# Finer output tail for the last batch, factor load split by group, and zero-padded full-height rank update for batch 1

A Trainium2 kernel in raw Bass, reviewed for correctness before it was run.

## The reference

~~~python
import numpy as np
import jax
import jax.numpy as jnp
def _softmax(x, axis=-1):
    return jax.nn.softmax(x, axis=axis)
def _gelu(x):
    return jax.nn.gelu(x, approximate=True)
def _silu(x):
    return jax.nn.silu(x)
def _sigmoid(x):
    return jax.nn.sigmoid(x)
def _layernorm(x, axis=-1, eps=1e-05):
    m = jnp.mean(x, axis=axis, keepdims=True)
    v = jnp.var(x, axis=axis, keepdims=True)
    return (x - m) / jnp.sqrt(v + eps)
def _scatter_add(tgt, idx, src, axis=0):
    return tgt.at[idx].add(src)
def _segment_sum(src, seg, n):
    return jax.ops.segment_sum(src, seg, n)
kernel_name = 'mk_cond_resid_d1_seqx_r2_cf21ce'
def setup_inputs(seed: int=0):
    np.random.seed(seed)
    _w = jnp.asarray
    def _rec_inputs():
        import jax
        import jax.numpy as jnp
        _rk = jax.random.key(seed)
        x = -0.0003929 + 0.9999 * jax.random.normal(jax.random.fold_in(_rk, 1), (32, 512, 512), jnp.float32)
        _lenS = 512 - jax.random.randint(jax.random.fold_in(_rk, 7), (32,), 0, max(1, 512 // 4) + 1, jnp.int32)
        _lenS2 = 512 - jax.random.randint(jax.random.fold_in(_rk, 8), (32,), 0, max(1, 512 // 4) + 1, jnp.int32)
        fside_Bx1x1024x16_0 = 0.00222621 + 0.99962 * jax.random.normal(jax.random.fold_in(_rk, 11), (32, 1, 512, 16), jnp.float32)
        cond_1024 = -0.00745576 + 0.997402 * jax.random.normal(jax.random.fold_in(_rk, 12), (32, 512), jnp.float32)
        return (x, fside_Bx1x1024x16_0, cond_1024)
    x, fside_Bx1x1024x16_0, cond_1024 = _rec_inputs()
    def _L0_cond_setup():
        import jax, jax.numpy as jnp
        import numpy as np
        B, F_, IN, OUT, R = (32, 256, 512, 512, 16)
        key = jax.random.key(seed)
        ks = jax.random.split(key, 6)
        x = jax.random.normal(ks[0], (B, F_, IN), dtype=jnp.float32)
        u = jax.random.normal(ks[1], (B, 1, OUT, R), dtype=jnp.float32)
        v = jax.random.normal(ks[2], (B, 1, IN, R), dtype=jnp.float32)
        b = jax.random.normal(ks[3], (B, 1, OUT), dtype=jnp.float32)
        lim = 1.0 / np.sqrt(IN)
        W = jax.random.uniform(ks[4], (OUT, IN), minval=-lim, maxval=lim, dtype=jnp.float32)
        fc_bias = jax.random.uniform(ks[5], (OUT,), minval=-lim, maxval=lim, dtype=jnp.float32)
        return {'x': x, 'u': u, 'v': v, 'b': b, 'W': W, 'fc_bias': fc_bias}
    _L0_cond_all = _L0_cond_setup()
    _L0_cond_in = {k: v for k, v in _L0_cond_all.items() if k in ('W', 'fc_bias')}
    del _L0_cond_all
    return {'x': x, 'fside_Bx1x1024x16_0': fside_Bx1x1024x16_0, 'cond_1024': cond_1024, 'L0_cond_W': _L0_cond_in['W'], 'L0_cond_fc_bias': _L0_cond_in['fc_bias']}
def reference(x, fside_Bx1x1024x16_0, cond_1024, L0_cond_W, L0_cond_fc_bias):
    import jax
    import jax.numpy as jnp
    def _L0_cond_ref(x, u, v, b, W, fc_bias):
        import jax, jax.numpy as jnp
        import numpy as np
        B, F_, IN, OUT, R = (32, 256, 512, 512, 16)
        inch = x.shape[-1]
        r = v.shape[-1]
        z1 = jnp.einsum('bfi,bir->bfr', x, v[:, 0]) / inch
        z = jnp.einsum('bfr,bor->bfo', z1, u[:, 0]) / r
        y = jnp.einsum('bfi,oi->bfo', x, W) + fc_bias + z + b
        return jax.nn.gelu(y, approximate=False)
    x = x + _L0_cond_ref(x, fside_Bx1x1024x16_0, fside_Bx1x1024x16_0, cond_1024[:, None, :], L0_cond_W, L0_cond_fc_bias)
    return x
_drawn_inputs = setup_inputs
def setup_inputs(seed=0):
    import zlib
    import numpy as np
    out = dict(_drawn_inputs(seed))
    spreads = {}
    factors = {'fside_Bx1x1024x16_0': 8.0, 'L0_cond_fc_bias': 3.98}
    for name, (base, spread) in spreads.items():
        noise = np.random.default_rng([zlib.crc32(name.encode()), seed]).standard_normal(out[name].shape)
        drawn = base * np.exp(spread * noise) if base else spread * noise
        out[name] = jnp.asarray(drawn.astype(out[name].dtype))
    for name, factor in factors.items():
        out[name] = (out[name] * factor).astype(out[name].dtype)
    return out
~~~

## The kernel before

This version passed the check below.

~~~python
from contextlib import ExitStack
import concourse.bass as bass
from concourse import mybir
P = 128
UNROLL = 4
def cond_residual_kernel(nc, x_t, x_first, w_t, factors, cond, fc_bias, out_t):
    fp32 = mybir.dt.float32
    fp32r = mybir.dt.float32r
    ALU = mybir.AluOpType
    ACT = mybir.ActivationFunctionType
    BATCHES, FEATURES, ROWS = x_t.shape
    CHUNKS = FEATURES // P
    GROUPS = BATCHES // UNROLL
    RANK = factors.shape[0] // UNROLL
    UPDATE_SCALE = 1.0 / (FEATURES * RANK)
    X_SLOTS = UNROLL
    SLOTS = 2
    TILES = 2
    TILE = P // TILES
    PART_DMAS = 5
    HALF = CHUNKS // 2
    PIECEWISE = 1
    WARM_UPS = 3
    EDGE = FEATURES // 2
    PHASES = ((0, 1), (2, 3), (1, 0), (3, 2))
    ctx = ExitStack()
    with ctx:
        def sb(name, shape, dt):
            return ctx.enter_context(nc.sbuf_tensor(name, shape, dt))
        def ps(name, shape, dt):
            return ctx.enter_context(nc.psum_tensor(name, shape, dt))
        def sem(name):
            return ctx.enter_context(nc.semaphore(name))
        base_w = sb("base_w", [P, CHUNKS, FEATURES], fp32)
        full_w = sb("full_w", [P, CHUNKS, FEATURES], fp32)
        w_high = [sb(f"w_high{s}", [P, CHUNKS, FEATURES], fp32r) for s in range(SLOTS)]
        w_low = [sb(f"w_low{s}", [P, CHUNKS, FEATURES], fp32r) for s in range(SLOTS)]
        x_in = [sb(f"x_in{s}", [P, CHUNKS, ROWS], fp32) for s in range(X_SLOTS)]
        x_high = [sb(f"x_high{s}", [P, CHUNKS, ROWS], fp32r) for s in range(SLOTS)]
        x_low = [sb(f"x_low{s}", [P, CHUNKS, ROWS], fp32r) for s in range(SLOTS)]
        result = [sb(f"result{s}", [P, CHUNKS, ROWS], fp32) for s in range(SLOTS)]
        f_first = sb("f_first", [P, FEATURES], fp32)
        f_parts = sb("f_parts", [UNROLL * RANK, GROUPS, 3, FEATURES], fp32)
        f_stack = [sb(f"f_stack{s}", [P, 2, FEATURES], fp32r) for s in range(SLOTS)]
        cond_sb = sb("cond_sb", [P, BATCHES, CHUNKS], fp32)
        fc_sb = sb("fc_sb", [P, CHUNKS], fp32)
        bias = sb("bias", [P, BATCHES * CHUNKS], fp32)
        idle = sb("idle", [P, ROWS], mybir.dt.bfloat16)
        idle_gelu = sb("idle_gelu", [P, 1], fp32)
        update = ps("update", [P, CHUNKS, FEATURES], fp32)
        y = [ps(f"y{m}", [P, ROWS], fp32) for m in range(CHUNKS)]
        f_first_loaded = sem("f_first_loaded")
        f_first_zeroed = sem("f_first_zeroed")
        edge_full_w_ready = sem("edge_full_w_ready")
        edge_w_high_ready = sem("edge_w_high_ready")
        f_loaded = [sem("f_loaded_group0"), sem("f_loaded_rest")]
        bias_loaded = sem("bias_loaded")
        w_loaded = [sem(f"w_loaded{c}") for c in range(CHUNKS)]
        x_first_loaded = [sem(f"x_first_loaded{c}") for c in range(CHUNKS)]
        x_loaded = [sem(f"x_loaded{s}") for s in range(X_SLOTS)]
        f_high_ready = sem("f_high_ready")
        f_low_ready = sem("f_low_ready")
        stacked = [sem(f"stacked{s}") for s in range(SLOTS)]
        bias_ready = sem("bias_ready")
        idle_zeroed = sem("idle_zeroed")
        update_ready = sem("update_ready")
        full_w_ready = sem("full_w_ready")
        w_high_ready = sem("w_high_ready")
        w_low_ready = sem("w_low_ready")
        x_high_ready = sem("x_high_ready")
        x_low_ready = sem("x_low_ready")
        half_summed = sem("half_summed")
        y_ready = sem("y_ready")
        gelu_ready = sem("gelu_ready")
        result_ready = sem("result_ready")
        stored = [sem(f"stored{s}") for s in range(SLOTS)]
        def made(b):
            if isinstance(b, int) and b < PIECEWISE:
                return CHUNKS * (b + 1)
            return CHUNKS * PIECEWISE + b - (PIECEWISE - 1)
        def piecewise(t, j):
            return isinstance(t, int) and UNROLL * t + j < PIECEWISE
        def batch_chunks(dram, b, chunks):
            return dram[bass.ds(b, 1)].rearrange("a (p c) f -> p (a c) f", c=CHUNKS)[:, chunks, :]
        def groups(engine, step):
            for j in range(UNROLL):
                step(0, j)
            with engine.Fori(1, GROUPS - 1) as t:
                for j in range(UNROLL):
                    step(t, j)
            for j in range(UNROLL):
                step(GROUPS - 1, j)
        def is_first(t, j):
            return isinstance(t, int) and t == 0 and j == 0
        def is_last(t, j):
            return isinstance(t, int) and t == GROUPS - 1 and j == UNROLL - 1
        def is_whole(t, j):
            return piecewise(t, j) or is_last(t, j)
        def half_rows(half):
            return slice(half * TILE, (half + 1) * TILE)
        def next_batch(t, j):
            return t + (j + 1) // UNROLL, (j + 1) % UNROLL
        def previous_batch(t, j):
            return (t, j - 1) if j else (t - 1, UNROLL - 1)
        def in_whole(t, j):
            return isinstance(t, int) and UNROLL * t + j <= PIECEWISE
        def load_x(engine, t, j):
            engine.dma_start(x_in[j][:, :, :],
                             batch_chunks(x_t, UNROLL * t + j, slice(0, CHUNKS))).then_inc(x_loaded[j], 16)
        block = ctx.enter_context(nc.Block())
        @block.sync
        def _(sp):
            def stack_factors(t, j):
                parts = f_parts[j * RANK:(j + 1) * RANK, bass.ds(t, 1), :, :].rearrange("r a h i -> r (a h) i")
                slot = j % SLOTS
                high, low = parts[:, 0:1, :], parts[:, 1:2, :]
                for copy in range(1 if in_whole(t, j) else TILES):
                    row = copy * TILE
                    for g, sides, pair in ((0, slice(0, 2), high.to_broadcast([RANK, 2, FEATURES])),
                                           (1, slice(0, 2), parts[:, 0:2, :]),
                                           (2, slice(0, 1), low), (2, slice(1, 2), high),
                                           (3, slice(0, 2), low.to_broadcast([RANK, 2, FEATURES]))):
                        sp.dma_start(f_stack[slot][row + g * RANK:row + (g + 1) * RANK, sides, :].bitcast(fp32),
                                     pair).then_inc(stacked[slot], 16)
            def load_first_x(c):
                sp.dma_start(x_in[0][:, c, :], x_first[c]).then_inc(x_first_loaded[c], 16)
            sp.dma_start(f_first[P - RANK:P, :], factors[0:RANK, 0, :]).then_inc(f_first_loaded, 16)
            load_first_x(0)
            sp.dma_start(base_w[:, 0, :], w_t[0]).then_inc(w_loaded[0], 16)
            sp.dma_start(f_parts[:, 0, 2, :], factors[:, 0, :]).then_inc(f_loaded[0], 16)
            for c in range(1, CHUNKS):
                load_first_x(c)
                sp.dma_start(base_w[:, c, :], w_t[c]).then_inc(w_loaded[c], 16)
            load_x(sp, 0, 1)
            sp.dma_start(cond_sb[:, :, :], cond).then_inc(bias_loaded, 16)
            sp.dma_start(fc_sb[:, :], fc_bias).then_inc(bias_loaded, 16)
            sp.wait_ge(f_low_ready, 1)
            stack_factors(0, 1)
            sp.dma_start(f_parts[:, 1:GROUPS, 2, :], factors[:, 1:GROUPS, :]).then_inc(f_loaded[1], 16)
            stack_factors(0, 2)
            load_x(sp, 0, 2)
            def step(t, j):
                b = UNROLL * t + j
                last_group = isinstance(t, int) and t == GROUPS - 1
                if not (last_group and j >= UNROLL - 3):
                    t3, j3 = t + (j + 3) // UNROLL, (j + 3) % UNROLL
                    sp.wait_ge(update_ready, made(b + 1))
                    stack_factors(t3, j3)
                if is_first(t, j):
                    load_x(sp, 0, 3)
                parts = [slice(0, HALF), slice(HALF, CHUNKS)]
                if is_last(t, j):
                    parts[1:] = [slice(m, m + 1) for m in range(HALF, CHUNKS)]
                for n, part in enumerate(parts):
                    sp.wait_ge(result_ready, 2 * b + n + 1)
                    sp.dma_start(batch_chunks(out_t, b, part),
                                 result[j % SLOTS][:, part, :]).then_inc(stored[j % SLOTS], 16)
                if j == 0 and not last_group:
                    sp.wait_ge(f_low_ready, t + 2)
                if not last_group:
                    load_x(sp, t + 1, j)
            groups(sp, step)
            sp.wait_ge(stored[0], 2 * 16 * BATCHES // SLOTS)
            sp.wait_ge(stored[1], 2 * 16 * BATCHES // SLOTS + 16 * (HALF - 1))
        @block.scalar
        def _(act):
            def split_factors(t):
                act.wait_ge(f_loaded[0 if isinstance(t, int) and t == 0 else 1], 16)
                nc.scalar.activation(f_parts[:, bass.ds(t, 1), 0, :].bitcast(fp32r),
                                     f_parts[:, bass.ds(t, 1), 2, :], ACT.Copy).then_inc(f_high_ready, 1)
            def split_x(t, j):
                act.wait_ge(x_loaded[j], 16 * (t + 1) if j else 16 * t)
                b = UNROLL * t + j
                if not (isinstance(t, int) and b < SLOTS):
                    act.wait_ge(y_ready, CHUNKS * (b - 1))
                nc.scalar.activation(x_high[j % SLOTS][:, :, :], x_in[j][:, :, :],
                                     ACT.Copy).then_inc(x_high_ready, 1)
            def split_w(t, j):
                act.wait_ge(full_w_ready, made(UNROLL * t + j))
                nc.scalar.activation(w_high[j % SLOTS][:, :, :], full_w[:, :, :],
                                     ACT.Copy).then_inc(w_high_ready, 1)
            def high_pieces(b, c):
                if b == 0:
                    act.wait_ge(x_first_loaded[c], 16)
                else:
                    act.wait_ge(x_loaded[b], 16)
                nc.scalar.activation(x_high[b][:, c, :], x_in[b][:, c, :], ACT.Copy).then_inc(x_high_ready, 1)
                rest = 0
                if b == 0 and c == 0:
                    act.wait_ge(edge_full_w_ready, 1)
                    nc.scalar.activation(w_high[0][:, 0, 0:EDGE], full_w[:, 0, 0:EDGE],
                                         ACT.Copy).then_inc(edge_w_high_ready, 1)
                    rest = EDGE
                act.wait_ge(full_w_ready, CHUNKS * b + c + 1)
                nc.scalar.activation(w_high[b][:, c, rest:FEATURES], full_w[:, c, rest:FEATURES],
                                     ACT.Copy).then_inc(w_high_ready, 1)
            def gelu(t, j, m):
                b = UNROLL * t + j
                act.wait_ge(y_ready, CHUNKS * b + (m if is_whole(t, j) else m // TILES * TILES + 1) + 1)
                if m == 0 and not (isinstance(t, int) and b < SLOTS):
                    act.wait_ge(stored[j % SLOTS], 2 * 16 * (UNROLL // SLOTS * t + j // SLOTS))
                if m == 0 and is_first(t, j):
                    act.wait_ge(bias_ready, 1)
                nc.scalar.activation(result[j % SLOTS][:, m, :], y[m][:, :], ACT.Gelu,
                                     bias=bias[:, bass.ds(b * CHUNKS + m, 1)]).then_inc(gelu_ready, 1)
            act.wait_ge(idle_zeroed, 1)
            nc.scalar.activation(idle_gelu[:, :], idle[:, 0:1], ACT.Gelu)
            for c in range(CHUNKS):
                high_pieces(0, c)
                if c == 0:
                    split_factors(0)
            def step(t, j):
                b = UNROLL * t + j
                last_group = isinstance(t, int) and t == GROUPS - 1
                tn, jn = next_batch(t, j)
                tp, jp = previous_batch(t, j)
                if not is_first(t, j) and not is_whole(tp, jp):
                    for m in range(TILES, CHUNKS):
                        gelu(tp, jp, m)
                if piecewise(tn, jn):
                    for c in range(CHUNKS // 2):
                        high_pieces(b + 1, c)
                elif not is_last(t, j):
                    split_x(tn, jn)
                    split_w(tn, jn)
                for m in range(CHUNKS if is_whole(t, j) else TILES):
                    gelu(t, j, m)
                if piecewise(tn, jn):
                    for c in range(CHUNKS // 2, CHUNKS):
                        high_pieces(b + 1, c)
                if j == 0 and not last_group:
                    split_factors(t + 1)
            groups(act, step)
        @block.vector
        def _(dve):
            def low_part(out, whole, high, ready):
                nc.vector.tensor_tensor(out, whole, high.bitcast(fp32), ALU.subtract).then_inc(ready, 1)
            def full_weights(chunks, start, stop, ready):
                nc.vector.scalar_tensor_tensor(full_w[:, chunks, start:stop], update[:, chunks, start:stop], UPDATE_SCALE,
                                               base_w[:, chunks, start:stop], ALU.mult, ALU.add).then_inc(ready, 1)
            def low_factors(t):
                dve.wait_ge(f_high_ready, t + 1)
                low_part(f_parts[:, bass.ds(t, 1), 1, :].bitcast(fp32r), f_parts[:, bass.ds(t, 1), 2, :],
                         f_parts[:, bass.ds(t, 1), 0, :], f_low_ready)
            def full_piece(b, c):
                n, one = CHUNKS * b + c + 1, slice(c, c + 1)
                rest = 0
                dve.wait_ge(update_ready, n)
                if b == 0:
                    dve.wait_ge(w_loaded[c], 16)
                if n == 1:
                    full_weights(one, 0, EDGE, edge_full_w_ready)
                    rest = EDGE
                if b > 0:
                    dve.wait_ge(w_high_ready, n - CHUNKS)
                    dve.wait_ge(w_low_ready, n - CHUNKS)
                full_weights(one, rest, FEATURES, full_w_ready)
            def low_pieces(b, c):
                n, one = CHUNKS * b + c + 1, slice(c, c + 1)
                dve.wait_ge(x_high_ready, n)
                low_part(x_low[b][:, one, :], x_in[b][:, one, :], x_high[b][:, one, :], x_low_ready)
                dve.wait_ge(w_high_ready, n)
                low_part(w_low[b][:, one, :], full_w[:, one, :], w_high[b][:, one, :], w_low_ready)
            nc.vector.memset(f_first[0:TILE, :], 0.0).then_inc(f_first_zeroed, 1)
            nc.vector.memset(f_first[TILE:P - RANK, :], 0.0).then_inc(f_first_zeroed, 1)
            for c in range(CHUNKS):
                full_piece(0, c)
                low_pieces(0, c)
                if c == 0:
                    low_factors(0)
            dve.wait_ge(bias_loaded, 2 * 16)
            nc.vector.tensor_tensor(bias[:, :].rearrange("p (b m) -> p b m", m=CHUNKS), cond_sb[:, :, :],
                                    fc_sb[:, :].rearrange("p (a m) -> p a m", a=1)
                                    .to_broadcast([P, BATCHES, CHUNKS]), ALU.add).then_inc(bias_ready, 1)
            def add_x(t, j, chunks):
                dve.wait_ge(gelu_ready, CHUNKS * (UNROLL * t + j) + chunks.stop)
                part = result[j % SLOTS][:, chunks, :]
                nc.vector.tensor_tensor(part, part, x_in[j][:, chunks, :], ALU.add).then_inc(result_ready, 1)
            def finish_previous(t, j):
                if not is_first(t, j):
                    add_x(*previous_batch(t, j), slice(HALF, CHUNKS))
                if j == 1 and not (isinstance(t, int) and t == GROUPS - 1):
                    low_factors(t + 1)
            def step(t, j):
                b = UNROLL * t + j
                tn, jn = next_batch(t, j)
                slot = jn % SLOTS
                if piecewise(tn, jn):
                    for c in range(HALF):
                        full_piece(b + 1, c)
                        low_pieces(b + 1, c)
                    for c in range(HALF, CHUNKS):
                        full_piece(b + 1, c)
                    for c in range(HALF, CHUNKS):
                        low_pieces(b + 1, c)
                elif not is_last(t, j):
                    dve.wait_ge(update_ready, made(b + 1))
                    dve.wait_ge(w_high_ready, made(b))
                    dve.wait_ge(w_low_ready, made(b))
                    full_weights(slice(0, CHUNKS), 0, FEATURES, full_w_ready)
                if not piecewise(t, j):
                    finish_previous(t, j)
                if not is_last(t, j) and not piecewise(tn, jn):
                    dve.wait_ge(x_high_ready, made(b + 1))
                    low_part(x_low[slot][:, :, :], x_in[jn][:, :, :], x_high[slot][:, :, :], x_low_ready)
                    dve.wait_ge(w_high_ready, made(b + 1))
                    low_part(w_low[slot][:, :, :], full_w[:, :, :], w_high[slot][:, :, :], w_low_ready)
                if piecewise(t, j):
                    finish_previous(t, j)
                add_x(t, j, slice(0, HALF))
            groups(dve, step)
            for m in range(HALF, CHUNKS):
                add_x(GROUPS - 1, UNROLL - 1, slice(m, m + 1))
        @block.gpsimd
        def _(pool):
            nc.gpsimd.memset(idle[:, :], 0.0).then_inc(idle_zeroed, 1)
        @block.tensor
        def _(pe):
            def high_high(slot, m, c):
                nc.tensor.matmul(y[m][:, :], w_high[slot][:, c, m * P:(m + 1) * P], x_high[slot][:, c, :],
                                 start=(c == 0), stop=False)
            def high_low(slot, m, c):
                nc.tensor.matmul(y[m][:, :], w_high[slot][:, c, m * P:(m + 1) * P], x_low[slot][:, c, :],
                                 start=False, stop=False)
            def low_high(slot, m, c):
                mm = nc.tensor.matmul(y[m][:, :], w_low[slot][:, c, m * P:(m + 1) * P], x_high[slot][:, c, :],
                                      start=False, stop=(c == CHUNKS - 1))
                if c == CHUNKS - 1:
                    mm.then_inc(y_ready, 1)
            def half_product(w, x, half, m, c, first, last):
                rows = half_rows(half)
                return nc.tensor.matmul(y[m][:, :], w[rows, c, m * P:(m + 1) * P], x[rows, c, :],
                                        start=first, stop=last)
            def halves(b, slot, phase):
                tiles = PHASES[phase]
                opens = phase < CHUNKS // TILES
                if opens:
                    pe.wait_ge(gelu_ready, CHUNKS * (b - 1) + max(tiles) + 1)
                else:
                    pe.wait_ge(half_summed, CHUNKS * (b - PIECEWISE) + max(tiles) + 1)
                for c in range(CHUNKS):
                    for half, m in enumerate(tiles):
                        half_product(w_high[slot], x_high[slot], half, m, c, opens and c == 0, False)
                    for half, m in enumerate(tiles):
                        half_product(w_high[slot], x_low[slot], half, m, c, False, False)
                if phase == 0:
                    pe.wait_ge(w_low_ready, made(b))
                for c in range(CHUNKS):
                    for half, m in enumerate(tiles):
                        mm = half_product(w_low[slot], x_high[slot], half, m, c, False,
                                          not opens and c == CHUNKS - 1)
                        if c == CHUNKS - 1:
                            mm.then_inc(half_summed if opens else y_ready, 1)
            def piece(b, c):
                n = CHUNKS * b + c + 1
                if c == CHUNKS - 1:
                    pe.wait_ge(x_low_ready, n)
                    pe.wait_ge(w_low_ready, n)
                    for m in range(CHUNKS):
                        high_high(b, m, c)
                        high_low(b, m, c)
                        low_high(b, m, c)
                    return
                pe.wait_ge(x_high_ready, n)
                if n == 1:
                    pe.wait_ge(edge_w_high_ready, 1)
                else:
                    pe.wait_ge(w_high_ready, n)
                for m in range(CHUNKS):
                    if n == 1 and m * P == EDGE:
                        pe.wait_ge(w_high_ready, 1)
                    if b > 0 and c == 0:
                        pe.wait_ge(gelu_ready, CHUNKS * (b - 1) + m + 1)
                    high_high(b, m, c)
                if n == 1:
                    first_update(2)
                pe.wait_ge(x_low_ready, n)
                for m in range(CHUNKS):
                    high_low(b, m, c)
                if n == 1:
                    first_update(3)
                if n == HALF + 1:
                    rank_update(0, 1)
                pe.wait_ge(w_low_ready, n)
                for m in range(CHUNKS):
                    low_high(b, m, c)
            def first_update(c):
                nc.tensor.matmul(update[:, c, :], f_first[:, c * P:(c + 1) * P], f_first[:, :],
                                 start=True, stop=True).then_inc(update_ready, 1)
            def rank_update(t, j):
                slot = j % SLOTS
                b = UNROLL * t + j
                uses = UNROLL // SLOTS * t + (j // SLOTS + 1 if slot else j // SLOTS)
                pe.wait_ge(stacked[slot], 16 * PART_DMAS * (TILES * uses - (1 if slot else 0)))
                if not piecewise(t, j):
                    pe.wait_ge(full_w_ready, made(b - 1))
                for c in range(CHUNKS):
                    if piecewise(t, j):
                        pe.wait_ge(full_w_ready, made(b - 2) + c + 1)
                    rows = half_rows(0 if in_whole(t, j) else c % TILES)
                    mm = nc.tensor.matmul(update[:, c, :], f_stack[slot][rows, 0, c * P:(c + 1) * P],
                                          f_stack[slot][rows, 1, :], start=True, stop=True)
                    if piecewise(t, j) or c == CHUNKS - 1:
                        mm.then_inc(update_ready, 1)
            pe.wait_ge(idle_zeroed, 1)
            for _ in range(WARM_UPS):
                nc.tensor.matmul(y[0][:, :], idle[:, 0:P], idle[:, :], start=True, stop=True)
            pe.wait_ge(f_first_zeroed, 2)
            pe.wait_ge(f_first_loaded, 16)
            first_update(0)
            first_update(1)
            for c in range(CHUNKS):
                piece(0, c)
            def step(t, j):
                b = UNROLL * t + j
                slot = j % SLOTS
                if is_first(t, j):
                    return
                if piecewise(t, j):
                    for c in range(CHUNKS):
                        if c == 1:
                            rank_update(*next_batch(t, j))
                        piece(b, c)
                    return
                if not is_last(t, j):
                    rank_update(*next_batch(t, j))
                pe.wait_ge(w_high_ready, made(b))
                pe.wait_ge(x_low_ready, made(b))
                if not is_last(t, j):
                    for phase in range(CHUNKS):
                        halves(b, slot, phase)
                    return
                for m in range(CHUNKS):
                    pe.wait_ge(gelu_ready, CHUNKS * (b - 1) + m + 1)
                    for c in range(CHUNKS):
                        high_high(slot, m, c)
                        high_low(slot, m, c)
                    if m == 0:
                        pe.wait_ge(w_low_ready, made(b))
                    for c in range(CHUNKS):
                        low_high(slot, m, c)
            groups(pe, step)
def kernel(x, fside_Bx1x1024x16_0, cond_1024, L0_cond_W, L0_cond_fc_bias):
    import numpy as np
    import concourse.bacc as bacc
    from concourse import mybir as _mybir
    from concourse.bass_utils import run_bass_kernel_spmd
    x = np.asarray(x)
    batches, rows, features = x.shape
    chunks = features // P
    rank = fside_Bx1x1024x16_0.shape[-1]
    x_t = np.ascontiguousarray(x.transpose(0, 2, 1))
    w_t = np.ascontiguousarray(np.asarray(L0_cond_W).reshape(P, chunks, P, chunks).transpose(3, 2, 1, 0)
                               .reshape(chunks, P, features))
    factors = np.asarray(fside_Bx1x1024x16_0).reshape(batches // UNROLL, UNROLL, P, chunks, rank)
    factors = np.ascontiguousarray(factors.transpose(1, 4, 0, 3, 2).reshape(UNROLL * rank, batches // UNROLL, features))
    x_first = np.ascontiguousarray(x[0].T.reshape(P, chunks, rows).transpose(1, 0, 2))
    cond = np.ascontiguousarray(np.asarray(cond_1024).reshape(batches, P, chunks).transpose(1, 0, 2))
    fc_bias = np.ascontiguousarray(np.asarray(L0_cond_fc_bias).reshape(P, chunks))
    nc = bacc.Bacc("TRN2", target_bir_lowering=False, num_devices=1)
    arrays = {"x_t": x_t, "x_first": x_first, "w_t": w_t, "factors": factors, "cond": cond, "fc_bias": fc_bias}
    args = [nc.dram_tensor(name, a.shape, _mybir.dt.from_np(a.dtype), kind="ExternalInput").ap()
            for name, a in arrays.items()]
    out_t = nc.dram_tensor("out_t", x_t.shape, _mybir.dt.float32, kind="ExternalOutput").ap()
    cond_residual_kernel(nc, *args, out_t)
    got = run_bass_kernel_spmd(nc, [arrays], core_ids=[0])
    return np.ascontiguousarray(got.results[0]["out_t"].transpose(0, 2, 1))
~~~

## The change

The end of the kernel is shortened by cutting the last chunk of the last batch into two half-row parts. Its GELU, residual add and store then overlap, and the final store is issued from the scalar engine's queue. The factor load is split so that group 1 arrives early and groups 2 to 7 are loaded after the start-up traffic. The first stacked rank update, for batch 1, now runs over all 128 rows of the array, with the unused 64 rows of `f_stack[1]` zeroed by GpSimd.

~~~diff
--- before.py
+++ after.py
@@ -21,8 +21,9 @@
     HALF = CHUNKS // 2
     PIECEWISE = 1
     WARM_UPS = 3
     EDGE = FEATURES // 2
+    LAST_PARTS = [(slice(CHUNKS - 1, CHUNKS), slice(n * EDGE, (n + 1) * EDGE)) for n in range(2)]
     PHASES = ((0, 1), (2, 3), (1, 0), (3, 2))
     ctx = ExitStack()
     with ctx:
         def sb(name, shape, dt):
@@ -52,15 +53,16 @@
         f_first_loaded = sem("f_first_loaded")
         f_first_zeroed = sem("f_first_zeroed")
         edge_full_w_ready = sem("edge_full_w_ready")
         edge_w_high_ready = sem("edge_w_high_ready")
-        f_loaded = [sem("f_loaded_group0"), sem("f_loaded_rest")]
+        f_loaded = [sem("f_loaded_group0"), sem("f_loaded_group1"), sem("f_loaded_rest")]
         bias_loaded = sem("bias_loaded")
         w_loaded = [sem(f"w_loaded{c}") for c in range(CHUNKS)]
         x_first_loaded = [sem(f"x_first_loaded{c}") for c in range(CHUNKS)]
         x_loaded = [sem(f"x_loaded{s}") for s in range(X_SLOTS)]
         f_high_ready = sem("f_high_ready")
         f_low_ready = sem("f_low_ready")
+        stack_zeroed = sem("stack_zeroed")
         stacked = [sem(f"stacked{s}") for s in range(SLOTS)]
         bias_ready = sem("bias_ready")
         idle_zeroed = sem("idle_zeroed")
         update_ready = sem("update_ready")
@@ -106,8 +108,12 @@
             return isinstance(t, int) and UNROLL * t + j <= PIECEWISE
         def load_x(engine, t, j):
             engine.dma_start(x_in[j][:, :, :],
                              batch_chunks(x_t, UNROLL * t + j, slice(0, CHUNKS))).then_inc(x_loaded[j], 16)
+        def store(engine, t, j, part):
+            chunks, cols = part
+            engine.dma_start(batch_chunks(out_t, UNROLL * t + j, chunks)[:, :, cols],
+                             result[j % SLOTS][:, chunks, cols]).then_inc(stored[j % SLOTS], 16)
         block = ctx.enter_context(nc.Block())
         @block.sync
         def _(sp):
             def stack_factors(t, j):
@@ -135,9 +141,9 @@
             sp.dma_start(cond_sb[:, :, :], cond).then_inc(bias_loaded, 16)
             sp.dma_start(fc_sb[:, :], fc_bias).then_inc(bias_loaded, 16)
             sp.wait_ge(f_low_ready, 1)
             stack_factors(0, 1)
-            sp.dma_start(f_parts[:, 1:GROUPS, 2, :], factors[:, 1:GROUPS, :]).then_inc(f_loaded[1], 16)
+            sp.dma_start(f_parts[:, 1, 2, :], factors[:, 1, :]).then_inc(f_loaded[1], 16)
             stack_factors(0, 2)
             load_x(sp, 0, 2)
             def step(t, j):
                 b = UNROLL * t + j
@@ -146,27 +152,28 @@
                     t3, j3 = t + (j + 3) // UNROLL, (j + 3) % UNROLL
                     sp.wait_ge(update_ready, made(b + 1))
                     stack_factors(t3, j3)
                 if is_first(t, j):
+                    sp.dma_start(f_parts[:, 2:GROUPS, 2, :], factors[:, 2:GROUPS, :]).then_inc(f_loaded[2], 16)
                     load_x(sp, 0, 3)
-                parts = [slice(0, HALF), slice(HALF, CHUNKS)]
+                whole_row = slice(0, ROWS)
+                parts = [(slice(0, HALF), whole_row), (slice(HALF, CHUNKS), whole_row)]
                 if is_last(t, j):
-                    parts[1:] = [slice(m, m + 1) for m in range(HALF, CHUNKS)]
+                    parts[1:] = [(slice(m, m + 1), whole_row) for m in range(HALF, CHUNKS - 1)] + [LAST_PARTS[0]]
                 for n, part in enumerate(parts):
                     sp.wait_ge(result_ready, 2 * b + n + 1)
-                    sp.dma_start(batch_chunks(out_t, b, part),
-                                 result[j % SLOTS][:, part, :]).then_inc(stored[j % SLOTS], 16)
+                    store(sp, t, j, part)
                 if j == 0 and not last_group:
                     sp.wait_ge(f_low_ready, t + 2)
                 if not last_group:
                     load_x(sp, t + 1, j)
             groups(sp, step)
             sp.wait_ge(stored[0], 2 * 16 * BATCHES // SLOTS)
-            sp.wait_ge(stored[1], 2 * 16 * BATCHES // SLOTS + 16 * (HALF - 1))
+            sp.wait_ge(stored[1], 2 * 16 * BATCHES // SLOTS + 16 * HALF)
         @block.scalar
         def _(act):
             def split_factors(t):
-                act.wait_ge(f_loaded[0 if isinstance(t, int) and t == 0 else 1], 16)
+                act.wait_ge(f_loaded[t if isinstance(t, int) and t < 2 else 2], 16)
                 nc.scalar.activation(f_parts[:, bass.ds(t, 1), 0, :].bitcast(fp32r),
                                      f_parts[:, bass.ds(t, 1), 2, :], ACT.Copy).then_inc(f_high_ready, 1)
             def split_x(t, j):
                 act.wait_ge(x_loaded[j], 16 * (t + 1) if j else 16 * t)
@@ -200,10 +207,14 @@
                 if m == 0 and not (isinstance(t, int) and b < SLOTS):
                     act.wait_ge(stored[j % SLOTS], 2 * 16 * (UNROLL // SLOTS * t + j // SLOTS))
                 if m == 0 and is_first(t, j):
                     act.wait_ge(bias_ready, 1)
-                nc.scalar.activation(result[j % SLOTS][:, m, :], y[m][:, :], ACT.Gelu,
-                                     bias=bias[:, bass.ds(b * CHUNKS + m, 1)]).then_inc(gelu_ready, 1)
+                columns = [slice(0, ROWS)]
+                if is_last(t, j) and m == CHUNKS - 1:
+                    columns = [cols for _, cols in LAST_PARTS]
+                for cols in columns:
+                    nc.scalar.activation(result[j % SLOTS][:, m, cols], y[m][:, cols], ACT.Gelu,
+                                         bias=bias[:, bass.ds(b * CHUNKS + m, 1)]).then_inc(gelu_ready, 1)
             act.wait_ge(idle_zeroed, 1)
             nc.scalar.activation(idle_gelu[:, :], idle[:, 0:1], ACT.Gelu)
             for c in range(CHUNKS):
                 high_pieces(0, c)
@@ -230,8 +241,10 @@
                         high_pieces(b + 1, c)
                 if j == 0 and not last_group:
                     split_factors(t + 1)
             groups(act, step)
+            act.wait_ge(result_ready, 2 * BATCHES + 2)
+            store(act, GROUPS - 1, UNROLL - 1, LAST_PARTS[1])
         @block.vector
         def _(dve):
             def low_part(out, whole, high, ready):
                 nc.vector.tensor_tensor(out, whole, high.bitcast(fp32), ALU.subtract).then_inc(ready, 1)
@@ -271,12 +284,12 @@
             dve.wait_ge(bias_loaded, 2 * 16)
             nc.vector.tensor_tensor(bias[:, :].rearrange("p (b m) -> p b m", m=CHUNKS), cond_sb[:, :, :],
                                     fc_sb[:, :].rearrange("p (a m) -> p a m", a=1)
                                     .to_broadcast([P, BATCHES, CHUNKS]), ALU.add).then_inc(bias_ready, 1)
-            def add_x(t, j, chunks):
-                dve.wait_ge(gelu_ready, CHUNKS * (UNROLL * t + j) + chunks.stop)
-                part = result[j % SLOTS][:, chunks, :]
-                nc.vector.tensor_tensor(part, part, x_in[j][:, chunks, :], ALU.add).then_inc(result_ready, 1)
+            def add_x(t, j, chunks, cols=slice(0, ROWS)):
+                dve.wait_ge(gelu_ready, CHUNKS * (UNROLL * t + j) + chunks.stop + cols.start // EDGE)
+                part = result[j % SLOTS][:, chunks, cols]
+                nc.vector.tensor_tensor(part, part, x_in[j][:, chunks, cols], ALU.add).then_inc(result_ready, 1)
             def finish_previous(t, j):
                 if not is_first(t, j):
                     add_x(*previous_batch(t, j), slice(HALF, CHUNKS))
                 if j == 1 and not (isinstance(t, int) and t == GROUPS - 1):
@@ -308,13 +321,16 @@
                 if piecewise(t, j):
                     finish_previous(t, j)
                 add_x(t, j, slice(0, HALF))
             groups(dve, step)
-            for m in range(HALF, CHUNKS):
+            for m in range(HALF, CHUNKS - 1):
                 add_x(GROUPS - 1, UNROLL - 1, slice(m, m + 1))
+            for chunks, cols in LAST_PARTS:
+                add_x(GROUPS - 1, UNROLL - 1, chunks, cols)
         @block.gpsimd
         def _(pool):
             nc.gpsimd.memset(idle[:, :], 0.0).then_inc(idle_zeroed, 1)
+            nc.gpsimd.memset(f_stack[1][TILE:P, :, :].bitcast(fp32), 0.0).then_inc(stack_zeroed, 1)
         @block.tensor
         def _(pe):
             def high_high(slot, m, c):
                 nc.tensor.matmul(y[m][:, :], w_high[slot][:, c, m * P:(m + 1) * P], x_high[slot][:, c, :],
@@ -390,15 +406,17 @@
             def rank_update(t, j):
                 slot = j % SLOTS
                 b = UNROLL * t + j
                 uses = UNROLL // SLOTS * t + (j // SLOTS + 1 if slot else j // SLOTS)
+                if in_whole(t, j):
+                    pe.wait_ge(stack_zeroed, 1)
                 pe.wait_ge(stacked[slot], 16 * PART_DMAS * (TILES * uses - (1 if slot else 0)))
                 if not piecewise(t, j):
                     pe.wait_ge(full_w_ready, made(b - 1))
                 for c in range(CHUNKS):
                     if piecewise(t, j):
                         pe.wait_ge(full_w_ready, made(b - 2) + c + 1)
-                    rows = half_rows(0 if in_whole(t, j) else c % TILES)
+                    rows = slice(0, P) if in_whole(t, j) else half_rows(c % TILES)
                     mm = nc.tensor.matmul(update[:, c, :], f_stack[slot][rows, 0, c * P:(c + 1) * P],
                                           f_stack[slot][rows, 1, :], start=True, stop=True)
                     if piecewise(t, j) or c == CHUNKS - 1:
                         mm.then_inc(update_ready, 1)
~~~

## The check

The check is the build for the chip, then a run in the instruction-level simulator with its race detector on. The run must end, and the outputs must be finite and agree with the reference within bounds. The ways it can end:

A. it passes
B. a data race: two accesses to the same memory (SBUF, PSUM or DRAM) that nothing orders, a PSUM bank conflict among them
C. a semaphore race: a wait that different increments can meet, or an increment or clear that is not ordered with a wait and can change what the wait sees
D. deadlock or hang: instructions wait on each other for ever, whether the build finds the cycle, the simulator stops, or the run times out
E. NaN or inf turns up in an output or on the way
F. wrong values: finite, but they differ from the reference by more than the check allows
G. a read of memory that was never written or still holds another tile's data, or an access out of bounds
H. the build refuses the kernel: no space, an operand or instruction that the hardware rules do not allow, or a check of the builder such as low-precision accumulation
I. the chip stops the program with an error

## The review, before the run

Constants: `CHUNKS`=4, `GROUPS`=8, `BATCHES`=32, `HALF`=2, `EDGE`=256, `PIECEWISE`=1. So `made(0)`=4, `made(1)`=5, and `made(b)`=4+b after that.

**Padded stack (`f_stack[1]` rows 64–127).**
- `in_whole` means b ≤ 1. `rank_update` is never called for b=0, so only `rank_update(0, 1)`, slot 1, takes `slice(0, P)`. The memset covers exactly that slot, both sides and all 512 columns.
- `stack_factors(0, 1)` writes rows 0–63 with five DMAs. These total 80, and PE waits for 16·5·(2·1−1)=80. All 128 rows are therefore written, and the zero rows add nothing to the product.
- Memset before matmul is ordered by `pe.wait_ge(stack_zeroed, 1)`.
- The next writer of rows 64–127 is `stack_factors(0, 3)`. SP first waits `update_ready` ≥ `made(1)`=5. Four of those increments are `first_update`s and the fifth is the last matmul of `rank_update(0, 1)`. Memset, matmul and DMA therefore form a chain.
- GpSimd waits on nothing, so the new wait cannot deadlock.
- The memset writes an `fp32r` tensor through `.bitcast(fp32)`. The stacking DMAs already write this tensor through the same view, and zero is exact in either format. A compute instruction writing it this way is new, so a build rule about producers of fp32r operands is a remaining doubt.

**Factor load.**
- `split_factors(0)` waits on `f_loaded[0]`. `split_factors(1)`, called from static t=0, waits on `f_loaded[1]`.
- In the `Fori`, t+1 is not an int, so groups 2–7 wait on `f_loaded[2]`. One DMA increments it to 16.
- That DMA is issued in SP's step (0,0), and its first consumer is ACT's step (1,0). Its issue depends only on `update_ready` ≥ 5, which does not need groups 2–7.
- Group 1's `f_low_ready` ≥ 2 needs only `f_loaded[1]`, which is issued before the loop.
- The late write touches `f_parts[:, 2:8, 2, :]`. Accesses in flight beside it use groups 0 and 1. The DVE read of plane 2 follows `f_high_ready`, which follows the load.

**Last chunk counts.**
- `gelu_ready`: 124 before batch 31, then 125, 126, 127 for m=0–2, then 128 and 129 for the two halves. `add_x` waits 126, 127, 128+0 and 128+256//256=129. All match.
- `result_ready`: 62 before batch 31, then 63 (chunks 0–1), 64 (chunk 2), 65 and 66 (halves). SP waits 63, 64, 65. ACT waits 2·32+2=66.
- `stored[1]`: 15 batches of two stores plus four stores is 34, or 544. SP waits 512+16·2=544. `stored[0]` stays at 512.
- `stored[1]` now has increments from two queues. ACT's reuse wait for batch 31 is 480, exactly the 30 earlier stores, and no batch-31 store can be issued before that GELU. The final wait needs every increment, so neither wait can be met by a different set.

**Overlap inside one row.** ACT writes columns 256–511 of `result[1][:, 3]` while DVE adds to columns 0–255 and SP stores those. The bytes are disjoint. The kernel already overlaps halves of `full_w[:, 0]` with `EDGE`. ACT's own store follows `result_ready` 66, which follows DVE's add, which follows the second GELU.

**PSUM.** Both GELU halves read `y[3]` after `y_ready` ≥ 128, when PE has finished. Each `update[:, c, :]` is one bank with `start=True`, so the 128-row matmul needs no new bank handling. DVE's previous read of it is covered by `full_w_ready` ≥ 4.

**Shapes and queues.** `store` pairs `[128, n, cols]` with `[128, n, cols]`, and the full-row slice leaves earlier stores as they were. An ACT-issued DMA is hardware DGE, as the Trainium skill's page "DMA: Bandwidth & Descriptors" states for SP and ACT. SP's final wait covers its completion.

**Numerics.** GELU bias, residual operands and the product are unchanged.

The place that deserves the least trust is the GpSimd memset into the fp32r stack, for the build rule only. Its ordering and coverage hold.

Chances: A 86%, B 3%, C 2%, D 1%, E 1%, F 1%, G 1%, H 4%, I 1%.

Forecast: A.

## The result

The version failed with a data race.

~~~text
RaceCondition: Serialization hazard (Pool instruction with Q7 core 4 writing SBUF partitions 64-79 then Pool instruction with Q7 core 0 writing SBUF partitions 64-79): the earlier instruction is Pool instruction #5 and engine Pool is only synchronized with Pool instructions through #4 when the current instruction issues; two Q7 cores both reading, or both writing, the same 16 SBUF partitions at the same time can corrupt data and hang the Pool engine (seen on trn2 hardware). Make the Pool engine wait for the earlier instruction's completion before it issues the current one.
Earlier instruction:
I-1024 :  PL Memset out=[dt.bfloat16@idle_set:[[512, 128], [1, 512]]] mode=Const constant=0  update:S[idle_zeroed]++1
Current instruction:
I-1025 :  PL Memset out=[dt.float32@f_stack1_set+65536:[[1024, 64], [1, 1024]]] mode=Const constant=0  update:S[stack_zeroed]++1
~~~

## The repair

A later version passed the same check. Against the failing version:

~~~diff
--- before.py
+++ after.py
@@ -276,6 +276,7 @@
                 low_part(w_low[b][:, one, :], full_w[:, one, :], w_high[b][:, one, :], w_low_ready)
             nc.vector.memset(f_first[0:TILE, :], 0.0).then_inc(f_first_zeroed, 1)
             nc.vector.memset(f_first[TILE:P - RANK, :], 0.0).then_inc(f_first_zeroed, 1)
+            nc.vector.memset(f_stack[1][TILE:P, :, :].bitcast(fp32), 0.0).then_inc(stack_zeroed, 1)
             for c in range(CHUNKS):
                 full_piece(0, c)
                 low_pieces(0, c)
@@ -329,7 +330,6 @@
         @block.gpsimd
         def _(pool):
             nc.gpsimd.memset(idle[:, :], 0.0).then_inc(idle_zeroed, 1)
-            nc.gpsimd.memset(f_stack[1][TILE:P, :, :].bitcast(fp32), 0.0).then_inc(stack_zeroed, 1)
         @block.tensor
         def _(pe):
             def high_high(slot, m, c):
~~~

## Which parts matter

Each of these was run through the same check:

- only the part of the repair at lines 279 to 279 (from `for c in range(CHUNKS):`) of the failing version: failed with a data race, as before
- only the part of the repair at lines 332 to 332 (from `nc.gpsimd.memset(f_stack[1][TILE:P, :, :].bitcast(fp32), 0.0).then_inc`) of the failing version: deadlocked ("DeadlockException: Deadlock detected! / simulate(): machine quiescent with 6 timeline(s) still parked — deadlock: /   core 0 I-1083: parked on SemWait { wait: SyncWait { sync_type: semaphore, id: 122, ant_name: Some("stack_zeroed"), wait_mode: sem_ge_imm, wait_value: Some(1), wait_reg: None }, receive_overhead_ns: 12 }")

## Why

**The fault.** The change puts a second instruction into the GpSimd block, directly after the first, with no wait between them:

`nc.gpsimd.memset(idle[:, :], 0.0).then_inc(idle_zeroed, 1)`
`nc.gpsimd.memset(f_stack[1][TILE:P, :, :].bitcast(fp32), 0.0).then_inc(stack_zeroed, 1)`

The two memsets write different tensors, so no byte is written twice. The hazard concerns Q7 cores and partitions. GpSimd divides each instruction among eight cores, 16 partitions each.

- `idle` is `[P, ROWS]`, so the first memset starts at partition 0 and covers 128 partitions. The message gives core 4 partitions 64–79.
- `TILE` is `P // TILES` = 64, so the second memset starts at partition 64 and covers 64 partitions. The message gives core 0 the same partitions 64–79. The tool therefore counts the core from the instruction's own start partition.

By that count, cores 0 to 3 of the second memset write the partitions that cores 4 to 7 write in the first. The message reports only the first such pair.

The Trainium skill's page "GPSIMD Engine Reference" says that consecutive Pool instructions are no barrier between cores. It gives core k partitions 16k to 16k+15 without naming a start partition, so the count from the start rests on the message alone. A core starts the next instruction once its own share is done. Core 0 can finish partitions 0–15 of `idle` and begin on partitions 64–79 of the stack while core 4 is still writing there.

The tool states the missing order directly: the earlier memset is Pool instruction #5, and Pool is "only synchronized with Pool instructions through #4" when the later one issues. Each memset increments a semaphore, but Pool waits on neither. PE's `pe.wait_ge(stack_zeroed, 1)` orders the second memset against the matmul, not against the first memset. The kernel before had a single Pool instruction in its code and so no such pair.

**The repair.** It deletes the Pool memset and adds the same memset, with the same `stack_zeroed` increment, to the vector block. The part runs show that both lines are needed.

- Adding the vector memset alone still failed with a data race. The two Pool memsets remain back to back. That version also has a second, unordered writer of the same stack rows. Its message is given only as "as before".
- Deleting the Pool memset alone deadlocked. The only wait on `stack_zeroed` is PE's, in `rank_update`. PE first reaches it in `piece(0, 2)`, where n = 3 = `HALF + 1`. With the memset gone, no instruction in the program increments that semaphore, so there is no holder to arrive later. The parked instruction I-1083 names this semaphore.

Together the lines cure the fault: Pool again has one instruction in the kernel's code, and no two Pool instructions of that code are left to collide. The vector memset comes before that block's first wait, so PE's wait is met early. The existing chain still holds: memset, `stack_zeroed`, `rank_update(0, 1)`, `update_ready`, then the later stacking DMAs into rows 64–127.

The factor split, the half-row tail and the scalar-queue store are unchanged by the repair, and the repaired version passed. They have nothing to do with the race.

A smaller repair follows the message's own advice: `pool.wait_ge(idle_zeroed, 1)` between the two Pool memsets. Not run.

**Not settled.** No run shows whether starting both memsets at the same partition would satisfy the checker. The Pool instructions numbered before #5 do not appear in the kernel's code. No run shown gives the time cost of moving the memset to the vector engine.

## On a chip

Possibly: the tool message says that two Q7 cores writing the same 16 SBUF partitions at once "can corrupt data and hang the Pool engine (seen on trn2 hardware)". The Trainium skill's page "GPSIMD Engine Reference" supports the missing barrier between cores, but the stale result it reports as measured is for a read after another core's write. How often this pair of memsets would do harm on a chip is not shown.

## The review in hindsight

The review forecast A and gave B 3%. It picked the right line as the least trusted, the GpSimd memset, but "for the build rule only", and closed with "Its ordering and coverage hold."

The ordering it had checked was memset against matmul and against the later DMA. The step "GpSimd waits on nothing, so the new wait cannot deadlock" was used only to rule out a deadlock. That same observation meant that the new memset was not ordered against the Pool memset above it. The review never listed that pair.

The code showed the pair before any run: two consecutive `nc.gpsimd.memset` lines, one from partition 0 over 128 partitions, one from `TILE`=64 over 64, and no wait. The tensors differ, so a check by bytes finds nothing. The check that was needed is which core writes which partitions, with cores counted from each instruction's start partition as the message counts them.

The counts for `gelu_ready`, `result_ready` and `stored`, and the factor load, stand: the repaired version leaves them as they were and passed. The doubt about writing the fp32r stack through a bitcast did not come true: the failing version reached the race detector, and the repaired one passed with the same view on the vector engine.

## What to carry to other kernels

When a change adds a second instruction to the GpSimd block, treat the two as unordered unless Pool waits for the first one's completion, by a wait or an explicit drain, even when they touch different tensors. Write down each instruction's start partition and extent and count cores from the start, 16 partitions each, as the tool does: 128 partitions from 0 followed by 64 partitions from 64 puts different cores on the same partitions. A semaphore that another engine waits on does not by itself order Pool against itself. When the instruction moves to another engine, its increment must move with it, or a waiter that no other increment serves parks for ever.
